# A change to a kernel

A Trainium2 kernel in raw Bass. Each change is traced through the code before it is run; then its result is given, and at the end why.

## The kernel

This version passes the check below. Parts that the changes do not touch are left out, as marked.

~~~python
from contextlib import ExitStack
import numpy as np
import concourse.bass as bass
from concourse import mybir
F32 = mybir.dt.float32
F32R = mybir.dt.float32r
ALU = mybir.AluOpType
ACT = mybir.ActivationFunctionType
AX_X = mybir.AxisListType.X
P = 128
B, L, D = 4, 1024, 256
KD = D // P
TILES = L // P
G_HEADS, G_DIM = 16, 16
UNITS = B * G_HEADS // 2
CH = 512
EPS = 1e-5
STORES = 2 * KD + KD
def flat(ap):
    return ap.rearrange("o p n -> (o p) n")
def apart(eng, passed):
    eng.sem_inc(passed, 1)
def prepare_tokens(nc, wt, x, wqkv_t, rope, ident_in, xnt, qs_dram, ks_dram, v_dram, stored):
    with ExitStack() as ctx:
        sb = lambda n, s, d=F32: ctx.enter_context(nc.sbuf_tensor(n, s, d))
        ps = lambda n, s: ctx.enter_context(nc.psum_tensor(n, s, F32))
# ... lines 27 to 32 stand in the diff
        moments = sb("moments", [P, 2, 4, 2])
# ... lines 34 to 40 stand in the diff
        split = sb("split", [P, 2, 4, 2, CH], F32R)
        v_sb = sb("v_sb", [P, 2, 4, D])
        ps_x = [ps(f"ps_x{k}", [P, CH]) for k in range(KD)]
        ps_qk = [ps(f"ps_qk{k}", [P, CH]) for k in range(2)]
        ps_v = [ps(f"ps_v{k}", [P, CH]) for k in range(2)]
        ps_t = [ps(f"ps_t{k}", [P, CH]) for k in range(2)]
        dve_passed, pool_passed = sem("a_dve_passed"), sem("a_pool_passed")
        consts_in = sem("consts_in")
        x_loaded = [sem(f"x_loaded{c}") for c in range(2)]
        half_set = sem("half_set")
        stats_done = sem("stats_done")
        moments_done = sem("moments_done")
        eps_added = sem("eps_added")
# ... lines 54 to 61 stand in the diff
        rope_cos = sem("rope_cos")
        rope_sin = sem("rope_sin")
        rope_sum = sem("rope_sum")
# ... lines 65 to 70 stand in the diff
                def load(i, c):
                    src = x[bass.ds(i, 1), c * CH:(c + 1) * CH, :].rearrange("o (t p) n -> p (o t) n", p=P)
                    sp.dma_start(x_in[:, c, :, :], src).then_inc(x_loaded[c], 16)
                def store(i, c):
                    sp.wait_ge(low_done, 8 * i + 4 * c + 4)
                    for part, dram in ((0, qs_dram), (1, ks_dram)):
                        for f in range(KD):
                            dst = dram[bass.ds(2 * i + f, 1), :, :, :, c * CH:(c + 1) * CH].rearrange("o h d s n -> (o h d) s n")
                            sp.dma_start(dst, split[:, c, 2 * part + f, :, :].bitcast(F32)).then_inc(stored[c], 16)
                    sp.wait_ge(v_copied, 8 * i + 4 * c + 4)
                    for f in range(KD):
                        dst = v_dram[bass.ds(2 * i + f, 1), c * 4:c * 4 + 4, :, :].rearrange("o t p n -> p (o t) n")
                        sp.dma_start(dst, v_sb[:, c, :, f * P:(f + 1) * P]).then_inc(stored[c], 16)
                load(0, 0)
                sp.dma_start(ident[:, :], ident_in).then_inc(consts_in, 16)
                sp.dma_start(wqkv[:, :, :], wqkv_t.rearrange("(k p) n -> p k n", p=P)).then_inc(consts_in, 16)
                sp.dma_start(table[:, :, :, :], rope.rearrange("(t p) s n -> p t s n", p=P)).then_inc(consts_in, 16)
                load(0, 1)
                def load_next(i):
                    for c in range(2):
                        sp.wait_ge(xn_done, 8 * i + 4 * c + 4)
                        load(i + 1, c)
                load_next(0)
                with sp.Fori(0, B - 2) as i:
                    store(i, 0)
                    load_next(i + 1)
                    store(i, 1)
                for i in (B - 2, B - 1):
                    for c in range(2):
                        store(i, c)
            @block.gpsimd
            def _(pool):
                nc.gpsimd.memset(half[:, :], -0.5).then_inc(half_set, 1)
                nc.gpsimd.memset(xnt[:, :, :, 0:1], 0.0).then_inc(half_set, 1)
                pool.wait_ge(half_set, 2)
                def inverse_deviation(i, c):
                    pool.wait_ge(moments_done, 8 * i + 4 * c + 4)
                    apart(pool, pool_passed)
                    nc.gpsimd.tensor_scalar(rstd[:, c, :], moments[:, c, :, 1], EPS, None, ALU.add).then_inc(eps_added, 1)
                    pool.wait_ge(eps_added, 2 * i + c + 1)
# ... lines 111 to 124 stand in the diff
                                pool.wait_ge(qk_turned, 8 * i + t - 1)
                            elif not isinstance(i, int) or i:
                                pool.wait_ge(qk_turned, 8 * i + t - 1)
                            nc.gpsimd.tensor_tensor(qkr[:, t % 2, :], roped[:, t % 2, :], turned[:, t % 2, :],
                                                    ALU.add).then_inc(rope_sum, 1)
                            if not last and t in (1, 4):
                                inverse_deviation(i + 1, t // 4)
                inverse_deviation(0, 0)
                inverse_deviation(0, 1)
                if wt:
                    pool.wait_ge(rstd_done, 2)
                    wt.clear(nc)
                body(0, False)
                with pool.Fori(1, B - 1) as i:
                    body(i, False)
                body(B - 1, True)
            @block.vector
            def _(dve):
                def normalise(i, c):
                    dve.wait_ge(x_loaded[c], 16 * i + 16)
                    for t in range(4):
                        nc.vector.bn_stats(stats[:, c, t, :], x_in[:, c, t, :]).then_inc(stats_done, 1)
                    dve.wait_ge(stats_done, 8 * i + 4 * c + 4)
                    apart(dve, dve_passed)
                    for t in range(4):
                        nc.vector.bn_aggr(moments[:, c, t, :], stats[:, c, t, :]).then_inc(moments_done, 1)
                def scale(i, c, before):
                    dve.wait_ge(rstd_done, 2 * i + c + 1)
                    if before:
                        dve.wait_ge(x_turned, 4 * i + 2 * c - 2)
                    for t in range(4):
                        nc.vector.tensor_scalar(xn[:, c, t, :], x_in[:, c, t, :], moments[:, c, t, 0:1],
                                                rstd[:, c, t:t + 1], ALU.subtract, ALU.mult).then_inc(xn_done, 1)
                def rotate(i, t, first):
                    dve.wait_ge(qk_mm, 8 * i + t + 1)
                    if t >= 2 or not first:
                        dve.wait_ge(rope_sum, 8 * i + t - 1)
                    src = ps_qk[t % 2][:, :].rearrange("p (h n) -> p h n", n=G_DIM)
                    cos = table[:, t, 0, :].rearrange("p (o n) -> p o n", o=1).broadcast_to([P, 2 * G_HEADS, G_DIM])
                    sin = table[:, t, 1, :].rearrange("p (o n) -> p o n", o=1)
                    a = roped[:, t % 2, :].rearrange("p (h n) -> p h n", n=G_DIM)
                    r = turned[:, t % 2, :].rearrange("p (h n) -> p h n", n=G_DIM)
                    hd = G_DIM // 2
                    nc.vector.tensor_tensor(a, src, cos, ALU.mult)
                    nc.vector.tensor_tensor(r[:, :, 0:hd], src[:, :, hd:], sin[:, :, 0:hd].broadcast_to([P, 2 * G_HEADS, hd]), ALU.mult)
                    nc.vector.tensor_tensor(r[:, :, hd:], src[:, :, 0:hd], sin[:, :, hd:].broadcast_to([P, 2 * G_HEADS, hd]),
                                            ALU.mult).then_inc(rope_sin, 1)
                def low(i, t):
                    dve.wait_ge(high_done, 8 * i + t + 1)
# ... lines 174 to 181 stand in the diff
                        elif not first:
                            low(i - 1, TILES - 1)
                        if not last and t in (1, 4):
                            normalise(i + 1, t // 4)
                        if not last and t in (3, 6):
                            scale(i + 1, t // 4, True)
                    if last:
                        low(i, TILES - 1)
                normalise(0, 0)
                normalise(0, 1)
# ... lines 192 to 197 stand in the diff
                body(B - 1, False, True)
            @block.scalar
# ... lines 200 to 210 stand in the diff
                    for t in range(TILES):
                        c = t // 4
                        if t % 4 == 0 and not first:
                            act.wait_ge(stored[c], 16 * STORES * i)
                        act.wait_ge(v_mm, 8 * i + t + 1)
# ... lines 216 to 226 stand in the diff
                body(B - 1, False, True)
            @block.tensor
            def _(pe):
# ... lines 230 to 236 stand in the diff
                        mm.then_inc(x_turned, 1)
                def project(i, t, first):
                    c, s = t // 4, slice((t % 4) * P, (t % 4 + 1) * P)
                    if t % 4 == 0:
                        pe.wait_ge(xs_done, 4 * i + 2 * c + 2)
# ... lines 242 to 252 stand in the diff
                    if t >= 2 or not first:
                        pe.wait_ge(low_done, 8 * i + t - 1)
                    for f in range(4):
                        mm = nc.tensor.transpose(ps_t[t % 2][:, f * P:(f + 1) * P], qkr[:, t % 2, f * P:(f + 1) * P], ident[:, :])
                    mm.then_inc(qk_turned, 1)
                def body(i, first, last):
                    if first:
                        turn_x(i, 0, True)
                    for t in range(TILES):
# ... lines 262 to 268 stand in the diff
                        elif not first:
                            turn_qk(i - 1, TILES - 1, False)
# ... lines 271 to 276 stand in the diff
                body(B - 1, False, True)
def global_attention(nc, wt, ident_in, qs_dram, ks_dram, v_dram, stored, o_dram, o_stored):
    with ExitStack() as ctx:
        sb = lambda n, s, d=F32: ctx.enter_context(nc.sbuf_tensor(n, s, d))
        ps = lambda n, s: ctx.enter_context(nc.psum_tensor(n, s, F32))
        sem = lambda n: ctx.enter_context(nc.semaphore(n))
        NB = 4
        BLOCK, PAIRS, TERMS, ROWS = 4 * G_DIM, 2 * G_DIM, 3 * G_DIM, 3 * G_DIM + 2
        ident = sb("g_ident", [P, P])
        q_st, k_st = zip(*[[sb(f"{n}_st{u}", [2 * BLOCK, L], F32R) for n in "qk"] for u in range(NB)])
        maxima = sb("maxima", [P, 2, 2, TILES, 2])
        row_max = sb("row_max", [P, 2, TILES])
        zeros = sb("zeros", [P, 2, TILES])
        max_hl = sb("max_hl", [P, 2, 2, TILES], F32R)
        max_rows = sb("max_rows", [4 * TILES, P])
        v_st = sb("v_st", [P, TILES, 2 * NB, 2 * G_DIM])
        v_in = sb("v_in", [P, TILES, P])
        probs = sb("probs", [P, 4, 2, L])
        o_sb = sb("o_sb", [P, 2, CH])
        ps_st = [ps(f"ps_st{j}", [P, L]) for j in range(2)]
        ps_m = [ps(f"ps_m{k}", [P, CH]) for k in range(3)]
        ps_o = ps("ps_o", [P, CH])
        pool_passed = sem("g_pool_passed")
        ident_loaded = sem("g_ident_loaded")
        v_ones = sem("v_ones")
        k_ones = sem("k_ones")
        qk_in = [sem(f"qk_in{u}") for u in range(NB)]
        v_loaded = sem("v_loaded")
        v_placed = sem("v_placed")
        m_ready = sem("m_ready")
        m_used = sem("m_used")
        max_found = sem("max_found")
        max_high = sem("max_high")
        split_done = sem("split_done")
        rows_in = [sem(f"rows_in{u}") for u in range(NB)]
        st_ready = sem("st_ready")
        exp_done = sem("exp_done")
        pv_done = sem("pv_done")
        o_copied = sem("o_copied")
        HALF = 2 * TILES
        TURN = 6
        TURNED = HALF + 4 * (TURN - 4)
        USES = 2 * HALF + 1
        LEAD = USES + HALF
        M_BANKS = 3
        ITERS = UNITS // NB
        LOADS = 16 * 8
        def products(n, kt):
            return 2 * (TILES * n + kt + 1)
        def side(e):
            return 1 - e // 2 % 2
        def rows(j, n):
            return slice(BLOCK * j, BLOCK * j + n)
        def bank(base, use):
            return ps_m[((base if isinstance(base, int) else LEAD) + use) % M_BANKS]
        def turned_at(n):
            if isinstance(n, int) and n == 0:
                return 2 * HALF
            return LEAD + USES * (n - 1) + (HALF if isinstance(n, int) and n == UNITS - 1 else TURNED)
        with nc.Block() as block:
            @block.sync
            def _(sp):
                def load(i, u, first=False):
                    for j in range(2):
                        head, at = 2 * u + j, BLOCK * j
                        src = qs_dram[bass.ds(i, 1), head, :, :, :].rearrange("o d s n -> (o d s) n")
                        sp.dma_start(q_st[u][at:at + PAIRS, :].bitcast(F32), src).then_inc(qk_in[u], 16)
                        src = ks_dram[bass.ds(i, 1), head, :, 0, :].rearrange("o d n -> (o d) n")
                        sp.dma_start(k_st[u][at:at + PAIRS, :].bitcast(F32),
                                     src.unsqueeze(1).broadcast_to([G_DIM, 2, L])).then_inc(qk_in[u], 16)
                        if first:
                            sp.wait_ge(k_ones, 2 * u + j + 1)
                        for dst, dram, s in ((q_st, qs_dram, 0), (k_st, ks_dram, 1)):
                            src = dram[bass.ds(i, 1), head, :, s, :].rearrange("o d n -> (o d) n")
                            sp.dma_start(dst[u][at + PAIRS:at + TERMS, :].bitcast(F32), src).then_inc(qk_in[u], 16)
                def load_v(i):
                    sp.dma_start(v_in[:, :, :], v_dram[bass.ds(i, 1), :, :, :].rearrange("o t p n -> p (o t) n")).then_inc(v_loaded, 16)
                def place_rows(i, u):
                    sp.wait_ge(m_used, turned_at(NB * i + u) + 1)
                    for j in range(2):
                        sp.dma_start(q_st[u][BLOCK * j + TERMS:BLOCK * j + ROWS, :].bitcast(F32),
                                     max_rows[j * 2 * TILES:(j + 1) * 2 * TILES, :]).then_inc(rows_in[u], 16)
                def store_o(i, u):
                    sp.wait_ge(o_copied, NB * i + u + 1)
                    dst = o_dram[bass.ds(NB * i + u, 1), :, :].rearrange("o p n -> (o p) n")
                    sp.dma_start(dst, o_sb[:, u % 2, :]).then_inc(o_stored[u % 2], 16)
                def body(i, first, last):
                    for u in range(NB):
# ... lines 365 to 370 left out
                        elif not last:
                            place_rows(i + 1, 0)
                        if not last:
# ... lines 374 to 378 left out
                    if last:
# ... lines 380 to 403 left out
            def _(pool):
                for cols in (slice(0, 1), slice(1 + G_DIM, 2 * G_DIM)):
                    nc.gpsimd.memset(v_st[:, :, :, cols], 1.0).then_inc(v_ones, 1)
                def place_v(i, kt):
                    pool.wait_ge(v_loaded, 16 * i + 16)
                    apart(pool, pool_passed)
                    nc.gpsimd.tensor_copy(v_st[:, kt, :, 1:1 + G_DIM], v_in[:, kt, :].rearrange("p (e n) -> p e n", n=G_DIM)).then_inc(v_placed, 1)
                def split_maxima(n):
# ... lines 412 to 416 left out
                    nc.gpsimd.tensor_tensor(max_hl[:, :, 1, :], row_max[:, :, :], max_hl[:, :, 0, :], ALU.subtract).then_inc(split_done, 1)
                def body(i, last):
                    for u in range(NB):
                        n = NB * i + u
                        if not last or u + 1 < NB:
                            pool.wait_ge(v_placed, TILES * (i + 1))
                            split_maxima(n + 1)
                        if not last:
# ... lines 425 to 441 left out
            def _(pe):
# ... lines 443 to 464 left out
                def scores(n, kt, u, j, h):
# ... lines 466 to 469 left out
                    mm = nc.tensor.matmul(ps_st[j][:, h * CH:(h + 1) * CH], k_st[u][r, kt * P:(kt + 1) * P],
                                          q_st[u][r, h * CH:(h + 1) * CH], start=True, stop=True)
                    if h == 1:
                        mm.then_inc(st_ready, 1)
                def product(n, kt, i, u, part):
# ... lines 475 to 480 left out
                    for j in range(2):
                        for h in range(2):
                            r = 32 * (2 * j + h)
                            mm = nc.tensor.matmul(ps_o[r:r + 32, q], v_st[:, kt, 2 * u + j, :],
                                                  probs[:, kt % 4, j, h * CH + q.start:h * CH + q.stop], start=(kt == 0 and part == 0), stop=(kt == TILES - 1 and part == 1))
                    mm.then_inc(pv_done, 1)
# ... lines 487 to 502 left out
                def body(i, first, last):
                    for u in range(NB):
# ... lines 505 to 508 left out
                        more1, more2 = not last or u + 1 < NB, not last or u + 2 < NB
# ... lines 510 to 530 left out
                        if last and u == NB - 1:
# ... lines 532 to 544 left out
            def _(dve):
# ... lines 546 to 562 left out
                def body(i, last):
                    for u in range(NB):
                        n = NB * i + u
                        base = LEAD + USES * n
                        more1, more2 = not last or u + 1 < NB, not last or u + 2 < NB
# ... lines 568 to 591 left out
            def _(act):
                def copy_o(n, i, u):
# ... lines 594 to 596 left out
                    nc.scalar.copy(o_sb[:, u % 2, :], ps_o[:, :]).then_inc(o_copied, 1)
                def body(i, first, last):
# ... lines 599 to 612 left out
                    if last:
# ... lines 614 to 621 left out
HEADS, HDIM = 8, 64
INNER = HEADS * HDIM
HID = int(D * 4 * 2 / 3)
CHUNKS = B * L // CH
# ... lines 626 to 634 left out
class Weights:
    def __init__(self, ctx, nc, wqkv, wo, ln_g, ln_b, w1, b1, w2, b2, mask_in, ident_in):
        sb = lambda n, s, d=F32: ctx.enter_context(nc.sbuf_tensor(n, s, d))
        per = lambda n, s: [sb(f"{n}{l}", s) for l in range(DEPTH)]
        sem = lambda n: ctx.enter_context(nc.semaphore(n))
        self.dram = dict(wqkv=wqkv, wo=wo, ln_g=ln_g, ln_b=ln_b, w1=w1, b1=b1, w2=w2, b2=b2, mask=mask_in, ident=ident_in)
        self.wqkv = [sb(f"wqkv_{n}", [P, KD, 3 * INNER], F32R) for n in ("high", "low")]
        self.w1 = [sb(f"w1_{n}", [P, KD, (2 * FT + 1) * P], F32R) for n in ("high", "low")]
        self.wo = sb("wo_l", [P, INNER // P, D])
        self.w2 = sb("w2_l", [P, FT + 1, D])
# ... lines 645 to 653 left out
        self.wqkv_dram = nc.dram_tensor("wqkv_raw", (DEPTH, D, 3 * INNER), F32, kind="Internal").ap()
        self.w1_dram = nc.dram_tensor("w1_raw", (DEPTH, D, 2 * HID), F32, kind="Internal").ap()
# ... lines 656 to 664 left out
    def clear(self, nc):
        nc.gpsimd.memset(self.w1[1][:, :, 2 * FT * P:].bitcast(F32), 0.0).then_inc(self.set, 1)
# ... lines 667 to 669 left out
        nc.gpsimd.memset(self.mean_w[:, :], 1.0 / D).then_inc(self.set, 1)
        nc.gpsimd.memset(self.parity[:, 0:1], 0.0)
        nc.gpsimd.memset(self.parity[:, 1:2], 1.0).then_inc(self.set, 1)
    def copy_raw(self, sp):
        sp.dma_start(self.wqkv_dram, self.dram["wqkv"]).then_inc(self.raw, 16)
        sp.dma_start(self.w1_dram, self.dram["w1"]).then_inc(self.raw, 16)
    def load_wqkv(self, sp, l):
        sp.dma_start(self.wqkv[1][:, :, :].bitcast(F32), self.wqkv_dram[l].rearrange("(k p) n -> p k n", p=P)).then_inc(self.wqkv_in, 16)
    def load_wo(self, sp, l):
        sp.dma_start(self.wo[:, :, :], self.dram["wo"][l].rearrange("(k p) n -> p k n", p=P)).then_inc(self.wo_in, 16)
    def load_w1(self, sp, l):
        for k in range(KD):
            rows = self.w1_dram[l, k * P:(k + 1) * P, :]
            dst = self.w1[1][:, k, :].bitcast(F32)
# ... lines 684 to 689 left out
    def early_x(self, c):
        if c < 2:
            return self.tables[0].rearrange("p (e a) b n -> p e (a b n)", e=2)[:, c, :].rearrange("p (t n) -> p t n", n=D)
        if c < 4:
            return self.tables[1].rearrange("p (e a) b n -> p e (a b n)", e=2)[:, c - 2, :].rearrange("p (t n) -> p t n", n=D)
        return self.rope[c - 4].rearrange("p k n -> p (k n)").rearrange("p (t n) -> p t n", n=D)
    def load_x(self, sp, x, x_in):
        for c in range(EARLY):
            src = x[c // 2, c % 2 * CH:(c % 2 + 1) * CH, :].rearrange("(t p) n -> p t n", p=P)
            sp.dma_start(self.early_x(c), src).then_inc(x_in, 16)
    def early_s(self, c):
        return self.wqkv[c // 3][:, :, c % 3 * CH:(c % 3 + 1) * CH].bitcast(F32)
# ... lines 702 to 704 left out
    def split_part(self, nc, pool, part):
        k, (w, loaded, count, high, low) = part % 2, ((self.wqkv, self.wqkv_in, 16, self.wqkv_high, self.wqkv_low),
                                                     (self.w1, self.w1_in, self.W1_LOADS, self.w1_high, self.w1_low))[part // 2]
# ... lines 708 to 710 left out
        nc.gpsimd.tensor_tensor(w[1][:, k, :], w[1][:, k, :].bitcast(F32), w[0][:, k, :], ALU.subtract).then_inc(low, 1)
        pool.wait_ge(low, k + 1)
    def load_small(self, nc, sp):
        get = lambda dst, src: sp.dma_start(dst, src).then_inc(self.small_in, 16)
# ... lines 715 to 727 left out
def local_layers(nc, wt, xpos, q_scale, k_scale, xnt, w_out_t, o_dram, o_stored, inv_dram, s_dram, s_stored, x, x_early):
    with ExitStack() as ctx:
        sb = lambda n, s, d=F32: ctx.enter_context(nc.sbuf_tensor(n, s, d))
        ps = lambda n: ctx.enter_context(nc.psum_tensor(n, [P, CH], F32))
        sem = lambda n: ctx.enter_context(nc.semaphore(n))
# ... lines 733 to 756 left out
        ps_q, ps_k, ps_v, ps_o = ps("ps_q"), ps("ps_k"), ps("ps_v"), ps("l_ps_o")
        ring = [ps(f"ring{b}") for b in range(2)]
        ffn = [ps(f"ffn{b}") for b in range(2)]
        dve_passed, pool_passed = sem("l_dve_passed"), sem("l_pool_passed")
# ... lines 761 to 806 left out
        PT, TQ, TK, SC = 0, 4, 5, 6
# ... lines 808 to 814 left out
        PLAN = ((0, 0, None, ("wqkv", 0)), (1, 0, None, None), (2, 0, 0, ("w1", 0)), ((3, CHUNKS), 0, 0, None),
                ((CHUNKS, CHUNKS + 2), 1, 0, ("wqkv", 1)), (CHUNKS + 2, 1, 1, ("w1", 1)), ((CHUNKS + 3, LAST), 1, 1, None),
                (LAST, None, 1, None), (LAST + 1, None, 1, None))
        def run(eng, body, prepare=None):
            for g, la, lf, weights in PLAN:
                if weights and weights[0] == "wqkv" and prepare:
                    prepare(*weights)
                if isinstance(g, int):
                    first = (lambda: prepare(*weights)) if weights and weights[0] == "w1" and prepare else None
# ... lines 824 to 836 left out
        with nc.Block() as block:
            @block.gpsimd
            def _(pool):
# ... lines 840 to 846 left out
                def body(g, la, lf, before_hidden=None):
                    for w in range(WPC):
# ... lines 849 to 852 left out
                        apart(pool, pool_passed)
# ... lines 854 to 868 left out
            def _(pe):
                def project(g, w, kinds):
# ... lines 871 to 873 left out
                    for n in kinds:
                        bank, done, free = ((ps_q, q_mm, roped), (ps_k, k_mm, roped), (ps_v, v_mm, v_out))[n]
                        if not isinstance(g, int) or W:
                            pe.wait_ge(free, W)
                        for e, (k, a, b) in enumerate(THREE):
                            mm = nc.tensor.matmul(bank[:, :], h[a][:, k, w * P:(w + 1) * P], wt.wqkv[b][:, k, n * INNER:(n + 1) * INNER],
                                                  start=(e == 0), stop=(e == len(THREE) - 1))
                        mm.then_inc(done, 1)
# ... lines 882 to 884 left out
                def turn_probs(W, p):
                    pe.wait_ge(p_ready, 4 * (W - 2) + p + 1)
                    ring_wait(W, PT + p)
                    for j in range(2):
                        for s in range(2):
                            mm = nc.tensor.transpose(ring[(PT + p) % 2][:, (2 * j + s) * P:(2 * j + s + 1) * P],
                                                     probs[:, 2 * p + j, s * P:(s + 1) * P], wt.ident[:, :])
                    mm.then_inc(ring_ready[(PT + p) % 2], 1)
                def values(W, w, p):
# ... lines 894 to 897 left out
                    for s, slot in enumerate(((ws - 1) % WPC, ws)):
                        for j in range(2):
                            head = 2 * p + j
                            mm = nc.tensor.matmul(ps_o[j * HDIM:(j + 1) * HDIM, p * P:(p + 1) * P],
                                                  v_ring[:, slot, head * HDIM:(head + 1) * HDIM], p_turned[:, p % 2, j, s, :],
                                                  start=(s == 0), stop=(s == 1))
                    if p == HEADS // 2 - 1:
                        mm.then_inc(pv_mm, 1)
                def turn_qk(W, s):
# ... lines 907 to 909 left out
                    for p in range(HEADS // 2):
                        mm = nc.tensor.transpose(ring[r % 2][:, p * P:(p + 1) * P], qk_n[:, s, p * P:(p + 1) * P], wt.ident[:, :])
                    mm.then_inc(ring_ready[r % 2], 1)
                def scores(W, w, half):
# ... lines 914 to 919 left out
                    for e in range(2):
                        p = 2 * half + e
                        for j in range(2):
                            head = slice(j * HDIM, (j + 1) * HDIM)
                            out = ring[j][:, 2 * e * P:(2 * e + 2) * P]
                            if ws:
                                mm = nc.tensor.matmul(out, q_t[head, p, :], k_ring[head, p, (ws - 1) * P:(ws + 1) * P], start=True, stop=True)
                            else:
                                nc.tensor.matmul(out[:, 0:P], q_t[head, p, :], k_ring[head, p, (WPC - 1) * P:], start=True, stop=True)
                                mm = nc.tensor.matmul(out[:, P:], q_t[head, p, :], k_ring[head, p, 0:P], start=True, stop=True)
                            if e:
                                mm.then_inc(ring_ready[j], 1)
                def ffn_fill(g, bank, use, operands, before_last=None):
                    if not isinstance(g, int) or (g - 2) * USES[bank] + use > 0:
                        pe.wait_ge(ffn_taken[bank], (g - 2) * USES[bank] + use)
                    for n, (a, b) in enumerate(operands):
                        if before_last and n == len(operands) - 1:
                            before_last()
                        mm = nc.tensor.matmul(ffn[bank][:, :], a, b, start=(n == 0), stop=(n == len(operands) - 1))
                    mm.then_inc(ffn_ready[bank], 1)
                def output_product(g, lf):
                    pe.wait_ge(o_out, WPC * (g - 1))
                    for m in range(KD):
                        ffn_fill(g, m, WO, [(wt.wo[:, p, m * P:(m + 1) * P], o_ring[:, bass.ds(g % 2, 1), p, :].rearrange("p o n -> p (o n)"))
                                            for p in range(HEADS // 2)])
                def shifted(src):
                    return src[:, 0, 1:], src[:, 1, 0:CH]
# ... lines 947 to 953 left out
                def hidden_tile(g, lf, f):
                    if f == 0:
                        pe.wait_ge(normed, KD * (g - 1))
                    for bank in range(2):
                        c = (bank * FT + f) * P
                        ffn_fill(g, bank, GATE + f, [(wt.w1[a][:, k, c:c + P], (f_high, f_low)[b][:, k, :]) for k, a, b in THREE])
                def tails(g, lf):
                    ffn_fill(g, 0, TAILS, [(wt.w1[a][:, k, 2 * FT * P:], (f_high, f_low)[b][:, k, :]) for k, a, b in THREE])
# ... lines 962 to 965 left out
                def project_o(c):
# ... lines 967 to 969 left out
                    for m in range(KD):
                        if c:
                            pe.wait_ge(s_copied, KD * (c - 1) + m + 1)
                        for f in range(KD):
                            mm = nc.tensor.matmul(ffn[m][:, :], w_out[:, f * D + m * P:f * D + (m + 1) * P], o_n[:, f, :], start=(f == 0), stop=(f == KD - 1))
                        mm.then_inc(s_ready, 1)
# ... lines 976 to 1047 left out
                def prepare(name, l):
                    if name == "wqkv":
# ... lines 1050 to 1056 left out
            def _(sp):
# ... lines 1058 to 1062 left out
                for s, scale in enumerate((q_scale, k_scale)):
# ... lines 1064 to 1072 left out
                for c in range(CHUNKS):
                    if c:
                        sp.wait_ge(divided, c)
                    for f in range(KD):
                        src = o_dram.rearrange("(i u) (j h r) n -> i h (u j) r n", u=4, j=2, h=2)[2 * (c // 2) + f, c % 2]
                        sp.dma_start(o_raw[:, f, :], src[:, 1:1 + G_DIM, :]).then_inc(o_in, 16)
                        src = inv_dram.rearrange("(i u) (j h) n -> i h (u j) n", u=4, j=2)[2 * (c // 2) + f, c % 2]
                        sp.dma_start(o_inv[:, f, :], src.unsqueeze(1).broadcast_to([8, G_DIM, CH])).then_inc(o_in, 16)
# ... lines 1081 to 1099 left out
            def _(act):
                def head_squares(W):
                    for s, (bank, mm) in enumerate(((ps_q, q_mm), (ps_k, k_mm))):
                        act.wait_ge(mm, W + 1)
# ... lines 1104 to 1106 left out
                def take_v(W, w):
                    act.wait_ge(v_mm, W + 1)
                    nc.scalar.copy(v_ring[:, w, :], ps_v[:, :]).then_inc(v_out, 1)
                def take_probs(W, p):
                    r = PT + p
                    act.wait_ge(ring_ready[r % 2], ring_use(W, r) + 1)
                    nc.scalar.copy(p_turned[:, p % 2, :, :, :].rearrange("p j s n -> p (j s n)"), ring[r % 2][:, :]).then_inc(ring_taken[r % 2], 1)
                def take_o(g, w):
                    act.wait_ge(pv_mm, WPC * g + w - 1)
                    chunk, ws = (g, w - 2) if w >= 2 else (g - 1, w + 2)
                    nc.scalar.copy(o_ring[:, bass.ds(chunk % 2, 1), :, ws * P:(ws + 1) * P].rearrange("p o h n -> p (o h) n"),
                                   ps_o[:, :].rearrange("p (h n) -> p h n", n=P)).then_inc(o_out, 1)
                def take_qk(W, w):
                    ws = (w - 1) % WPC
                    act.wait_ge(ring_ready[TQ % 2], ring_use(W, TQ) + 1)
                    nc.scalar.copy(q_t[:, :, :].rearrange("p h n -> p (h n)"), ring[TQ % 2][:, :]).then_inc(ring_taken[TQ % 2], 1)
                    act.wait_ge(ring_ready[TK % 2], ring_use(W, TK) + 1)
                    nc.scalar.copy(k_ring[:, :, ws * P:(ws + 1) * P], ring[TK % 2][:, :].rearrange("p (h n) -> p h n", n=P)).then_inc(ring_taken[TK % 2], 1)
# ... lines 1125 to 1132 left out
                def take_s(c):
                    if c:
                        act.wait_ge(s_stored, 16 * c)
                    for m in range(KD):
                        act.wait_ge(s_ready, KD * c + m + 1)
                        nc.scalar.copy(s_sb[:, m, :], ffn[m][:, :]).then_inc(s_copied, 1)
# ... lines 1139 to 1208 left out
                def prepare(name, l):
                    if l == 0:
                        return
                    w, loaded, count, done = ((wt.wqkv, wt.wqkv_in, 16, wt.wqkv_high) if name == "wqkv" else
                                              (wt.w1, wt.w1_in, wt.W1_LOADS, wt.w1_high))
                    act.wait_ge(loaded, count * (l + 1))
                    for k in range(KD):
                        nc.scalar.copy(w[0][:, k, :], w[1][:, k, :].bitcast(F32)).then_inc(done, 1)
# ... lines 1217 to 1221 left out
            def _(dve):
                def take_h(g, n):
                    if not isinstance(g, int) or g:
                        dve.wait_ge(v_mm, WPC * g)
                    src = lambda k, s: xnt[:, k, bass.ds(n, 1), s].rearrange("p o n -> p (o n)")
                    cols = (slice(1, 1 + CH), slice(0, CH))
                    for k in range(KD):
                        nc.vector.tensor_copy(h[0][:, k, :], src(k, cols[k])).then_inc(h_high, 1)
                    for k in range(KD):
                        dve.wait_ge(h_high, KD * g + k + 1)
                        nc.vector.tensor_tensor(h[1][:, k, :], src(k, cols[k]), h[0][:, k, :], ALU.subtract).then_inc(h_ready, 1)
                def rotate(g, w, la):
                    W = WPC * g + w
                    tab = tables[la][:, bass.ds((g % 2) * WPC + w, 1), :, :].rearrange("p o s n -> p (o s) n")
# ... lines 1236 to 1238 left out
                    for s, bank in enumerate((ps_q, ps_k)):
# ... lines 1240 to 1246 left out
                    for s, bank in enumerate((ps_q, ps_k)):
# ... lines 1248 to 1259 left out
                def mask_and_max(g, w, half):
# ... lines 1261 to 1266 left out
                    for n in range(4 * half, 4 * half + 4):
                        head, r = scored(n), SC + n // 2
                        if n % 2 == 0:
                            dve.wait_ge(ring_ready[r % 2], ring_use(W, r) + 1)
                            apart(dve, dve_passed)
                        src = ring[r % 2][:, (n % 2) * 2 * P:(n % 2 + 1) * 2 * P]
                        ins = nc.vector.tensor_tensor_reduce(pair(probs[:, head, :]), pair(src), mask, -1.0, 3.4e38, ALU.add, ALU.min, neg_max[:, head:head + 1])
# ... lines 1274 to 1285 left out
                def x_chunk(n, k, s):
                    return xnt[:, k, bass.ds(n, 1), s].rearrange("p o n -> p (o n)")
                def add_attention(g, n):
                    nc.vector.tensor_scalar(mid[:, :, 0:1], mid[:, :, CH:CH + 1], wt.parity[:, bass.ds(g % 2, 1)], None, ALU.mult).then_inc(carried, 1)
# ... lines 1290 to 1304 left out
                def shift(g, lf):
# ... lines 1306 to 1312 left out
                    for k in range(KD):
                        dve.wait_ge(f_high_done, 2 * (g - 2) + k + 1)
                        nc.vector.tensor_tensor(f_low[:, k, :], centred[:, k, :], f_high[:, k, :], ALU.subtract).then_inc(normed, 1)
# ... lines 1316 to 1328 left out
                def carry(g, n):
                    for m in range(KD):
                        dve.wait_ge(ffn_taken[1 - m], (g - 2) * USES[1 - m] + W2 + m + 1)
                    nc.vector.tensor_scalar(xnt[:, :, bass.ds((n + 1) % CHUNKS, 1), 0:1].rearrange("p k o n -> p k (o n)"),
                                            xnt[:, :, bass.ds(n, 1), CH:CH + 1].rearrange("p k o n -> p k (o n)"),
                                            wt.parity[:, bass.ds((g + 1) % 2, 1)], None, ALU.mult).then_inc(x_out, 1)
                def body(g, la, lf, before_hidden=None):
                    n = g - 2 - CHUNKS * lf if lf is not None else None
                    for w in range(WPC):
# ... lines 1338 to 1340 left out
                        if w == 0 and (not isinstance(g, int) or g < LAST):
                            nc.vector.tensor_copy(wt.mask[:, 2:3, :], wt.mask[:, bass.ds(g % 2, 1), :]).then_inc(mask_picked, 1)
# ... lines 1343 to 1387 left out
                def prepare(name, l):
                    if l == 0:
                        scale_tables(0 if name == "wqkv" else 1)
                        return
                    w, high, done = (wt.wqkv, wt.wqkv_high, wt.wqkv_low) if name == "wqkv" else (wt.w1, wt.w1_high, wt.w1_low)
                    for k in range(KD):
                        dve.wait_ge(high, KD * l + k + 1)
                        nc.vector.tensor_tensor(w[1][:, k, :], w[1][:, k, :].bitcast(F32), w[0][:, k, :], ALU.subtract).then_inc(done, 1)
# ... lines 1396 to 1410 left out
def combine(nc, wt, x, x_early, xnt, s_dram, s_stored, out):
    with ExitStack() as ctx:
        sb = lambda n, s: ctx.enter_context(nc.sbuf_tensor(n, s, F32))
        sem = lambda n: ctx.enter_context(nc.semaphore(n))
        s_late = sb("s_late", [P, CHUNKS - EARLY, KD, CH])
        x_late = sb("x_late", [P, CHUNKS - EARLY, 4, D])
        silu = sb("silu", [P, 2, KD, CH])
        gated = sb("gated", [P, 2, KD, CH])
        result = sb("result", [P, 2, 4, D])
        ps_t = [[ctx.enter_context(nc.psum_tensor(f"ps_t{c}{m}", [P, CH], F32)) for m in range(2)] for c in range(2)]
# ... lines 1421 to 1433 left out
        with nc.Block() as block:
            @block.sync
            def _(sp):
                for n in range(EARLY, CHUNKS):
                    sp.dma_start(s_late[:, n - EARLY, :, :], s_dram[n]).then_inc(s_late_in, 16)
                for n in range(EARLY, CHUNKS):
                    src = x[n // 2, n % 2 * CH:(n % 2 + 1) * CH, :].rearrange("(t p) n -> p t n", p=P)
                    sp.dma_start(x_late[:, n - EARLY, :, :], src).then_inc(x_late_in, 16)
# ... lines 1442 to 1448 left out
            def _(act):
                for n in range(CHUNKS):
                    for k in range(KD):
                        if n >= 2:
                            act.wait_ge(gated_done[k], n - 1)
                        nc.scalar.activation(silu[:, n % 2, k, :], xnt[:, k, n, 1:], ACT.Silu).then_inc(silu_done[k], 1)
# ... lines 1455 to 1489 left out
            def _(pe):
                for n in range(CHUNKS):
# ... lines 1492 to 1495 left out
                    for m in range(2):
                        for t in range(2):
                            for k in range(KD):
                                q = slice((2 * m + t) * P, (2 * m + t + 1) * P)
                                mm = nc.tensor.transpose(ps_t[n % 2][m][:, t * D + k * P:t * D + (k + 1) * P], gated[:, n % 2, k, q], wt.ident[:, :])
                        mm.then_inc(turned_back, 1)
# ... lines 1502 to 1524 left out
def gated_attention_kernel(nc, x, w_qkv_t, w_out_t, wqkv, q_scale, k_scale, wo, ln_g, ln_b, w1, b1, w2, b2,
                           rope, xpos, masks, ident, spread, out):
    with ExitStack() as ctx:
        internal = lambda n, s: nc.dram_tensor(n, s, F32, kind="Internal").ap()
        xnt = ctx.enter_context(nc.sbuf_tensor("xnt", [P, KD, CHUNKS, 1 + CH], F32))
# ... lines 1530 to 1538 left out
        with ExitStack() as layers:
            wt = Weights(layers, nc, wqkv, wo, ln_g, ln_b, w1, b1, w2, b2, masks, ident)
            prepare_tokens(nc, wt, x, w_qkv_t, rope, ident, xnt, qs_dram, ks_dram, v_dram, stored)
            global_attention(nc, wt, ident, qs_dram, ks_dram, v_dram, stored, o_dram, o_stored)
            local_layers(nc, wt, xpos, q_scale, k_scale, xnt, w_out_t, o_dram, o_stored, inv_dram, s_dram, s_stored, x, x_early)
            combine(nc, wt, x, x_early, xnt, s_dram, s_stored, out)
# ... lines 1545 to 1548 left out
def kernel(**inputs):
# ... lines 1550 to 1561 left out
    for i, (shape, dtype) in enumerate(_OUTS):
# ... lines 1563 to 1568 left out
~~~

## The check

Each version is built for the chip and then run in the instruction-level simulator with its race detector on. The run must end, and the outputs must be finite and agree with the reference within bounds. A version can fail by a data race, a semaphore race, a deadlock, NaN or inf, wrong values, a read of memory that it has not written, or a refusal by the build. The simulator fills memory that was never written with NaN and refuses most reads of bytes that still belong to an earlier tile.

## Change 1, to the kernel above

~~~diff
--- before.py
+++ after.py
@@ -27,6 +27,7 @@
         sem = lambda n: ctx.enter_context(nc.semaphore(n))
         ident = sb("a_ident", [P, P])
         wqkv = sb("a_wqkv", [P, KD, 3 * D])
+        w_parts = [w[:, :, 0:3 * D] for w in wt.wqkv]
         table = sb("a_rope", [P, TILES, 2, G_DIM])
         x_in = sb("x_in", [P, 2, 4, D])
         stats = sb("stats", [P, 2, 4, 6])
@@ -34,7 +35,7 @@
         half = sb("half", [P, 4])
         rstd = sb("rstd", [P, 2, 4])
         xn = sb("xn", [P, 2, 4, D])
-        xs = sb("xs", [P, 2, KD, CH])
+        xs = [sb("xs_high", [P, 2, KD, CH], F32R), wt.w1[0][:, :, 0:2 * CH].rearrange("p k (c n) -> p c k n", c=2)]
         roped = sb("roped", [P, 2, 2 * D])
         turned = sb("turned", [P, 2, 2 * D])
         qkr = sb("qkr", [P, 2, 2 * D])
@@ -54,8 +55,11 @@
         rstd_done = sem("rstd_done")
         xn_done = sem("xn_done")
         x_turned = sem("x_turned")
+        w_high, w_low = sem("a_w_high"), sem("a_w_low")
+        xs_high = sem("xs_high")
         xs_done = sem("xs_done")
         xnt_done = sem("xnt_done")
+        edge_done = sem("edge_done")
         qk_mm = sem("qk_mm")
         v_mm = sem("v_mm")
         v_copied = sem("v_copied")
@@ -65,6 +69,7 @@
         qk_turned = sem("qk_turned")
         high_done = sem("high_done")
         low_done = sem("low_done")
+        TERMS3 = [(k, a, b) for k in range(KD) for a, b in ((0, 0), (0, 1), (1, 0))]
         with nc.Block() as block:
             @block.sync
             def _(sp):
@@ -111,14 +116,11 @@
                     nc.gpsimd.tensor_tensor(rstd[:, c, :], rstd[:, c, :], half[:, :], ALU.pow).then_inc(rstd_done, 1)
                 def body(i, last):
                     for c in range(2):
-                        pool.wait_ge(xs_done, 4 * i + 2 * c + 2)
-                        apart(pool, pool_passed)
-                        for k in range(KD):
-                            nc.gpsimd.tensor_copy(xnt[:, k, bass.ds(2 * i + c, 1), 1:].rearrange("p o n -> p (o n)"),
-                                                  xs[:, c, k, :]).then_inc(xnt_done, 1)
                         if c == 0:
+                            pool.wait_ge(xnt_done, 4 * i + 2)
+                            apart(pool, pool_passed)
                             nc.gpsimd.tensor_copy(xnt[:, :, bass.ds(2 * i + 1, 1), 0:1].rearrange("p k o n -> p k (o n)"),
-                                                  xs[:, 0, :, CH - 1:]).then_inc(xnt_done, 1)
+                                                  xnt[:, :, bass.ds(2 * i, 1), CH:].rearrange("p k o n -> p k (o n)")).then_inc(edge_done, 1)
                         for t in range(4 * c, 4 * c + 4):
                             pool.wait_ge(rope_sin, 8 * i + t + 1)
                             if t >= 2:
@@ -174,8 +176,19 @@
                     c, s = t // 4, slice((t % 4) * P, (t % 4 + 1) * P)
                     nc.vector.tensor_tensor(split[:, c, :, 1, s], ps_t[t % 2][:, :].rearrange("p (f n) -> p f n", f=4),
                                             split[:, c, :, 0, s], ALU.subtract).then_inc(low_done, 1)
+                def x_low(i, c):
+                    for k in range(KD):
+                        dve.wait_ge(xs_high, 4 * i + 2 * c + k + 1)
+                        src = xnt[:, k, bass.ds(2 * i + c, 1), 1:].rearrange("p o n -> p (o n)")
+                        nc.vector.tensor_tensor(xs[1][:, c, k, :], src, xs[0][:, c, k, :], ALU.subtract).then_inc(xs_done, 1)
                 def body(i, first, last):
+                    if first:
+                        x_low(i, 0)
                     for t in range(TILES):
+                        if t == 3:
+                            x_low(i, 1)
+                        if t == TILES - 1 and not last:
+                            x_low(i + 1, 0)
                         rotate(i, t, first)
                         if t:
                             low(i, t - 1)
@@ -192,6 +205,9 @@
                 scale(0, 0, False)
                 scale(0, 1, False)
                 dve.wait_ge(consts_in, 48)
+                for k in range(KD):
+                    dve.wait_ge(w_high, k + 1)
+                    nc.vector.tensor_tensor(w_parts[1][:, k, :], wqkv[:, k, :], w_parts[0][:, k, :], ALU.subtract).then_inc(w_low, 1)
                 body(0, True, False)
                 with dve.Fori(1, B - 1) as i:
                     body(i, False, False)
@@ -200,11 +216,11 @@
             def _(act):
                 def take_x(i, c, first):
                     if not first:
-                        act.wait_ge(xnt_done, 5 * i + 2 * c - 2)
                         act.wait_ge(v_mm, 8 * i + 4 * c - 4)
                     act.wait_ge(x_turned, 2 * (2 * i + c) + 2)
                     for k in range(KD):
-                        nc.scalar.copy(xs[:, c, k, :], ps_x[k][:, :]).then_inc(xs_done, 1)
+                        nc.scalar.copy(xnt[:, k, bass.ds(2 * i + c, 1), 1:].rearrange("p o n -> p (o n)"), ps_x[k][:, :]).then_inc(xnt_done, 1)
+                        nc.scalar.copy(xs[0][:, c, k, :], ps_x[k][:, :]).then_inc(xs_high, 1)
                 def body(i, first, last):
                     if first:
                         take_x(i, 0, True)
@@ -216,11 +232,14 @@
                         nc.scalar.copy(v_sb[:, c, t % 4, :], ps_v[t % 2][:, 0:D]).then_inc(v_copied, 1)
                         if t == 2:
                             take_x(i, 1, first)
-                        if t == TILES - 1 and not last:
+                        if t == TILES - 2 and not last:
                             take_x(i + 1, 0, False)
                         act.wait_ge(qk_turned, 8 * i + t + 1)
                         nc.scalar.copy(split[:, c, :, 0, (t % 4) * P:(t % 4 + 1) * P],
                                        ps_t[t % 2][:, :].rearrange("p (f n) -> p f n", f=4)).then_inc(high_done, 1)
+                act.wait_ge(consts_in, 48)
+                for k in range(KD):
+                    nc.scalar.copy(w_parts[0][:, k, :], wqkv[:, k, :]).then_inc(w_high, 1)
                 body(0, True, False)
                 with act.Fori(1, B - 1) as i:
                     body(i, False, False)
@@ -230,7 +249,7 @@
                 def turn_x(i, c, first):
                     pe.wait_ge(xn_done, 8 * i + 4 * c + 4)
                     if c or not first:
-                        pe.wait_ge(xs_done, 4 * i + 2 * c)
+                        pe.wait_ge(xs_high, 4 * i + 2 * c)
                     for k in range(KD):
                         for t in range(4):
                             mm = nc.tensor.transpose(ps_x[k][:, t * P:(t + 1) * P], xn[:, c, t, k * P:(k + 1) * P], ident[:, :])
@@ -242,11 +261,11 @@
                     if t >= 2 or not first:
                         pe.wait_ge(rope_sin, 8 * i + t - 1)
                         pe.wait_ge(v_copied, 8 * i + t - 1)
-                    for k in range(KD):
-                        mm = nc.tensor.matmul(ps_qk[t % 2][:, :], xs[:, c, k, s], wqkv[:, k, 0:2 * D], start=(k == 0), stop=(k == KD - 1))
+                    for n, (k, a, b) in enumerate(TERMS3):
+                        mm = nc.tensor.matmul(ps_qk[t % 2][:, :], xs[a][:, c, k, s], w_parts[b][:, k, 0:2 * D], start=(n == 0), stop=(n == len(TERMS3) - 1))
                     mm.then_inc(qk_mm, 1)
-                    for k in range(KD):
-                        mm = nc.tensor.matmul(ps_v[t % 2][:, 0:D], xs[:, c, k, s], wqkv[:, k, 2 * D:], start=(k == 0), stop=(k == KD - 1))
+                    for n, (k, a, b) in enumerate(TERMS3):
+                        mm = nc.tensor.matmul(ps_v[t % 2][:, 0:D], xs[a][:, c, k, s], w_parts[b][:, k, 2 * D:], start=(n == 0), stop=(n == len(TERMS3) - 1))
                     mm.then_inc(v_mm, 1)
                 def turn_qk(i, t, first):
                     pe.wait_ge(rope_sum, 8 * i + t + 1)
@@ -262,7 +281,7 @@
                         project(i, t, first)
                         if t == 2:
                             turn_x(i, 1, first)
-                        if t == TILES - 1 and not last:
+                        if t == TILES - 2 and not last:
                             turn_x(i + 1, 0, False)
                         if t:
                             turn_qk(i, t - 1, first)
@@ -271,6 +290,7 @@
                     if last:
                         turn_qk(i, TILES - 1, False)
                 pe.wait_ge(consts_in, 48)
+                pe.wait_ge(w_low, KD)
                 body(0, True, False)
                 with pe.Fori(1, B - 1) as i:
                     body(i, False, False)
~~~

### Trace

1. The hunks in order, without judgement.
 - `w_parts` names columns 0:768 of `wt.wqkv[0]` and `wt.wqkv[1]`.
 - `xs` becomes a list: `xs_high` (new, F32R) and a view of `wt.w1[0][:, :, 0:2 * CH]`.
 - New semaphores `w_high`, `w_low`, `xs_high`, `edge_done`; `TERMS3` has 6 terms.
 - Pool: the bulk `xnt` copies go, and the edge copy now reads `xnt` after `xnt_done >= 4i+2`.
 - DVE: `x_low` is added before t=0 (first trip only), at t=3 and at t=7; the low weight part is formed before the bodies.
 - ACT: `take_x` writes `xnt` and `xs[0]`, and loses its `xnt_done` wait; its next-i call moves from t=7 to t=6; it makes the high weight part.
 - PE: `turn_x` waits `xs_high`; `project` runs 6 matmuls per product; the next `turn_x` moves to t=6; a `w_low` wait is added.

2. Shapes and space. `HID` = int(682.67) = 682. FT is not printed; if it is 682 // 128 = 5, w1 has 11·128 = 1408 columns, so 0:1024 fits and splits into c=2, n=512. The wqkv tensors have 1536 columns, so 0:768 fits. Old `xs` took 2·2·512·4 = 8192 bytes per partition and `xs_high` takes the same, so SBUF does not grow.

3. Does anything else touch `wt.w1[0]` or `wt.wqkv` in this phase? The sync queue here loads only x, `ident`, `wqkv`, `table` and stores results. `wt.clear(nc)` on Pool writes `self.w1[1][:, :, 2 * FT * P:]`, the other w1 tensor. Lines 667 to 669 of `clear` are left out and are not guessed at. The printed loads into these tensors are methods not called in this block. No printed line collides.

4. Operand legality. Both matmul operands are F32R. ACT writes both high parts and DVE both low parts as F32R, so no plain F32 bytes are renamed. DVE subtracts an F32R tensor from an F32 one, as `low` does with `split`. Each product writes one bank: 512 fp32 columns is 2 KiB. The Trainium skill's PSUM page states that the first matmul of a group clears the bits and the rest accumulate; `start=(n == 0)` does so once per bank, for six terms. `ps_qk` and `ps_v` are different banks.

5. Are the weights written before use? ACT waits `consts_in >= 48`, which is all three constant DMAs, then copies k=0,1 with `w_high` 1,2. DVE waits `w_high >= k+1`, subtracts and raises `w_low`. PE waits `w_low >= 2` before any product. The chain closes through DVE.

6. `xnt_done` has a new count. ACT raises it twice per `take_x`, so after `take_x(i, 0)` it is 4i+2. Pool waits 2, 6, 10, 14 for i=0..3 and reads column 512 of chunk 2i, the last of 513. All increments come from ACT in order, so none from another place can satisfy the wait. The edge write is to column 0 of chunk 2i+1, while ACT writes 1: there, so the bytes are disjoint. The initial memset of column 0 is ordered by `half_set >= 2` on Pool.

7. Does `xs_high` cover the preceding `xnt` copy that DVE reads in `x_low`? Both are ACT copies, and only the second raises `xs_high`. The Trainium skill's PSUM page says ScalarE's queue is strict FIFO, and its ScalarE page says back-to-back ACTIVATEs overlap by about 93 ns, so overlap alone would not settle it. The second copy has the same shape and starts later in one in-order pipe, so its engine-attached increment comes after the first's last element. `rotate` relies on the same form: three DVE writes with one `rope_sin`. `xs_high` for (i, c, k) is 4i+2c+k+1, exactly the wait.

8. Reuse of `xs[0]` and `xs[1]`, and of `ps_x`. `take_x(1, 0)` waits `v_mm >= 8+0-4 = 4`: tiles 0 to 3 of i=0 are projected. `take_x(1, 1)` waits 8, all tiles of i=0. PE's projections themselves followed `xs_done`, so the earlier `x_low` has read `xs[0]`. DVE overwrites `xs[1]` only after the new `xs_high`, hence after the same `v_mm`. The removed `xnt_done` wait protected Pool's reads of `xs`, which no longer exist. For `ps_x`, `turn_x` waits `xs_high >= 4i+2c`, after both ACT reads of each bank; DVE reads the SBUF copy and not the bank.

9. Does the earlier turn deadlock? First trip: PE `turn_x(0,0)` needs `xn_done` 4, raised before DVE's body. ACT raises `xs_high` 2, DVE `xs_done` 2, PE projects t=0. At t=2 PE turns (0,1), needing `xn_done` 8 and `xs_high` 2. ACT at t=2 takes it after `v_mm` 3 and raises `xs_high` to 4. DVE at t=3 forms `xs_done` 4 before `rotate(0,3)`; PE's t=4 needs 4. PE's project at t=3 needs only `rope_sin` 2 and `v_copied` 2, so no cycle arises.

10. Next, t=6 of i=0. PE projects, then `turn_x(1,0)` needs `xn_done` 12, from `scale(1,0)` at DVE's t=3, which needs `rstd_done` 3 from Pool's t=1. ACT at t=6 waits `v_mm` 7, copies v, waits `x_turned` 6 and raises `xs_high` 6. DVE at t=7 waits for 5 and 6; its `rotate(0,6)` is already issued, so PE's `turn_qk(0,6)` is free to proceed. In body 1, PE's t=0 needs `xs_done` 6, `rope_sin` 7 and `v_copied` 7, all available, then turns (0,7), which releases ACT's t=7.

11. Middle and last trips. For i=2, `x_low(3,0)` waits `xs_high` 13 and 14, from `take_x(3,0)` with `v_mm` 20. For i=3 the `not last` guards skip the t=6 and t=7 work on all three engines alike; `x_low(3,1)` brings `xs_done` to 16, which project t=4 awaits as 12+2+2. `scale` still waits `x_turned` 4i+2c-2, met by the earlier turn. Chunk indices end at 7 of 8.

12. Values: high·high, high·low and low·high are summed, and only low·low is dropped, so the products stay close to fp32. `xnt` itself receives the unrounded PSUM value.

13. The riskiest new access is DVE's and PE's use of `wt.w1[0]` as `xs[1]`; `act.wait_ge(v_mm, 8 * i + 4 * c - 4)` followed by `xs_high` closes its reuse. No fault follows from the printed lines, so a pass is forecast, with the unprinted lines of `clear` and the builder's view of the borrowed tensors as the remaining doubt.

Verdict before the run: it passes the check (chance of passing: 84 in 100).

### Result

The version passed the check. It also gave the right result on a Trainium2 chip.

## Why change 1 passed

A near version failed with a data race:

~~~text
PsumBankConflict: PSUM bank conflict (core 0): DVE READ(ps_x0) and the earlier Activation READ(ps_x0) both use PSUM bank 0, partitions 0-31, and nothing orders them: the earlier instruction is Activation instruction #5 and engine DVE is only synchronized with Activation instructions through #3.
Prior Instruction I-735 : ACT TensorCopy out=[dt.float32@xnt_set+1:[[8208, 128], [1, 512]]] in=[dt.float32@ps_x0_set:[[512, 128], [1, 512]]]  update:S[xnt_done]++1
[cut]
~~~

From that version to this one:

~~~diff
--- before.py
+++ after.py
@@ -180,5 +180,6 @@
                     for k in range(KD):
                         dve.wait_ge(xs_high, 4 * i + 2 * c + k + 1)
-                        nc.vector.tensor_tensor(xs[1][:, c, k, :], ps_x[k][:, :], xs[0][:, c, k, :], ALU.subtract).then_inc(xs_done, 1)
+                        src = xnt[:, k, bass.ds(2 * i + c, 1), 1:].rearrange("p o n -> p (o n)")
+                        nc.vector.tensor_tensor(xs[1][:, c, k, :], src, xs[0][:, c, k, :], ALU.subtract).then_inc(xs_done, 1)
                 def body(i, first, last):
                     if first:
@@ -219,7 +220,6 @@
                     act.wait_ge(x_turned, 2 * (2 * i + c) + 2)
                     for k in range(KD):
+                        nc.scalar.copy(xnt[:, k, bass.ds(2 * i + c, 1), 1:].rearrange("p o n -> p (o n)"), ps_x[k][:, :]).then_inc(xnt_done, 1)
                         nc.scalar.copy(xs[0][:, c, k, :], ps_x[k][:, :]).then_inc(xs_high, 1)
-                    for k in range(KD):
-                        nc.scalar.copy(xnt[:, k, bass.ds(2 * i + c, 1), 1:].rearrange("p o n -> p (o n)"), ps_x[k][:, :]).then_inc(xnt_done, 1)
                 def body(i, first, last):
                     if first:
@@ -250,6 +250,5 @@
                     pe.wait_ge(xn_done, 8 * i + 4 * c + 4)
                     if c or not first:
-                        pe.wait_ge(xs_done, 4 * i + 2 * c)
-                        pe.wait_ge(xnt_done, 4 * i + 2 * c)
+                        pe.wait_ge(xs_high, 4 * i + 2 * c)
                     for k in range(KD):
                         for t in range(4):
~~~

The easiest place to break was the third consumer of each `ps_x` bank. In the near version ACT issued both `xs[0]` copies, which raise `xs_high`, then both `xnt` copies from the same banks. DVE waited for `xs_high` and itself read `ps_x[k][:, :]`.

The message names the pair: the DVE read of `ps_x0` and I-735, the ACT copy to `xnt` that raises `xnt_done`. DVE was ordered through Activation instruction #3 while I-735 is #5. That fits two weight copies, two `xs[0]` copies, then the `xnt` copy.

The present `x_low` takes `src` from `xnt` in SBUF, so DVE never touches the bank. ACT now issues the `xnt` copy before the `xs[0]` copy of the same k, so `dve.wait_ge(xs_high, 4 * i + 2 * c + k + 1)` also covers that write; this ordering is the checker's reading, as "synchronized … through #3" shows.

The deciding rule, in the message and on the Trainium skill's PSUM page: two engines on one bank and quadrant conflict, reads against reads included. The page reports wrong data on silicon; no chip run of the near version is shown.

The trace in hindsight. The forecast was right. Step 8 decided it: "DVE reads the SBUF copy and not the bank", with step 7 showing that `xs_high` comes after the `xnt` copy of the same k. The recounted waits hold: `xnt_done` 2, 6, 10, 14; `v_mm` 4, 8, 20; `xs_high` 13 and 14; `xs_done` 16.

Step 2's FT was a guess, and step 3 left lines 667 to 669 open; the result settles both for this check. Step 7's completion argument was partly inference; the message's "through #3" and the pass support it in the checker. Step 13 named the borrowed `wt.w1[0]` as riskiest, while the near version broke at the bank reads.

To carry over. When a second engine starts consuming a PSUM result that another engine copies out, check every read of that bank, reads against reads included, and check that the semaphore waited on is raised after the last of the copies it must cover.
